# A change to a kernel

A Trainium2 kernel in raw Bass. Each change is traced through the code before it is run; then its result is given, and at the end why.

## The inputs

The reference program's inputs, by name, type and shape:

~~~text
x: float32 [8, 128, 256]
ctx_2048: float32 [8, 128, 256]
L0_attn_Wq: float32 [256, 256]
L0_attn_Wk: float32 [256, 256]
L0_attn_Wv: float32 [256, 256]
L0_attn_Wo: float32 [256, 256]
L0_xattn_ssm_kernel: float32 [16, 256]
L0_xattn_D: float32 [16]
L0_ffn_gate_W_packed: int32 [2048, 128]
L0_ffn_gate_scales: float32 [2048, 8]
L0_ffn_up_W_packed: int32 [2048, 128]
L0_ffn_up_scales: float32 [2048, 8]
L0_ffn_down_W_packed: int32 [256, 1024]
L0_ffn_down_scales: float32 [256, 64]
~~~

## The kernel

This version passes the check below. Parts that the changes do not touch are left out, as marked.

~~~python
from contextlib import ExitStack
import concourse.bass as bass
from concourse import mybir
F32, F16, BF16, I32 = mybir.dt.float32, mybir.dt.float16, mybir.dt.bfloat16, mybir.dt.int32
F8, U8 = mybir.dt.float8e4, mybir.dt.uint8
ACT = mybir.ActivationFunctionType
ALU = mybir.AluOpType
AX = mybir.AxisListType
P = 128
B = 8
D = 256
CHUNKS = D // P
H = 16
DH = D // H
HD = 8
NPAIR = 5
NSLOT = 8
DIAG = 11
YROW = 52
MLP = 2048
STEPS = MLP // D
UNITS = STEPS * 4
RW = 4
HALF = 512
EPS = 1e-5
SCALE = 1.0 / 128 ** 0.5
NEG = -1.0e30
W_GAIN = 16.0
MAX_GAIN = 8.0
DECODE_GAIN = 2.0 ** 6 * W_GAIN
UP_SCALE = 1.0 / W_GAIN
def build(nc, x_d, ctx_d, wqkv_d, wo_d, ker_d, skip_d, gu_scale_d, down_scale_d, codes_d, out_d):
    scr = nc.dram_tensor("qk_scratch", (2, 2, 2, DH, H, HALF), F16, kind="Internal").ap()
    kscr = nc.dram_tensor("kscr", (H, 384, 2), F16, kind="Internal").ap()
    ctx = ExitStack()
    with ctx:
        def sb(name, shape, dt=F32):
            return ctx.enter_context(nc.sbuf_tensor(name, shape, dt))
        def sem(name):
            return ctx.enter_context(nc.semaphore(name))
        def view(ap, dims, offset=0):
            return bass.AP(ap.tensor, ap.offset + offset, [list(ap.ap[0])] + [list(d) for d in dims])
        X = sb("X", [P, B, D])
        XN = sb("XN", [P, B, D])
# ... lines 45 to 53 left out
        KVR = 4
        KV = arena[:, 3072:5632].bitcast(F16).rearrange("p (r m s n) -> p r m s n", r=KVR, m=2, s=2)
        T = arena[:, 5632:9728].bitcast(F16).rearrange("p (h l s) -> p h l s", h=H, s=2)
        KPR = 2
# ... lines 58 to 60 left out
        Z = arena[:, 0:4096].rearrange("p (r n) -> p r n", r=2)
        spare = XN[:, :, :].rearrange("p b d -> p (b d)")
        xh32 = xTh[:, :, :].rearrange("p c t -> p (c t)").bitcast(F32)
        xl32 = xTl[:, :, :].rearrange("p c t -> p (c t)").bitcast(F32)
        SOON = 2
        def codes(j):
            return (spare[:, 0:768] if j < SOON else arena[:, 5632 + 768 * (j % 2):6400 + 768 * (j % 2)]).bitcast(I32)
        def scales(j):
            return spare[:, 768:1536] if j < SOON else arena[:, 7168 + 768 * (j % 2):7936 + 768 * (j % 2)]
        def bits(j):
            return (xh32[:, 0:384] if j < SOON else arena[:, 8704:9088]).bitcast(I32)
        def bits2(j):
            return (xl32[:, 0:768] if j < SOON else arena[:, 4608:5376]).bitcast(I32)
# ... lines 74 to 79 left out
        QK = sb("QK", [P, 2, 2, H // 2, HALF], F16)
        late = QK[:, 0].rearrange("p a b c -> p (a b c)").bitcast(F32)
        VR = 4
        val = late[:, 0:2048].rearrange("p (r t) -> p r t", r=VR)
        IR = 4
# ... lines 85 to 87 left out
        PR = 4
        PT = sb("PT", [P, PR, 4, P])
# ... lines 90 to 101 left out
        R = sb("R", [P, 2, 2 * H, HD])
# ... lines 103 to 122 left out
        psum = ctx.enter_context(nc.psum_tensor("bank", [P, 8, 512], F32))
        bank = [psum[:, i, :] for i in range(8)]
# ... lines 125 to 169 left out
        s_g, s_u = sem("s_g"), sem("s_u")
        s_gel, s_act, s_ih, s_il, s_down = sem("s_gel"), sem("s_act"), sem("s_ih"), sem("s_il"), sem("s_down")
        s_il_last = sem("s_il_last")
        s_ilv = sem("s_ilv")
        s_fin, s_out = sem("s_fin"), sem("s_out")
        block = ctx.enter_context(nc.Block())
        CONV_EARLY = 8
        EARLY = 4
        DECODE_AHEAD = 7
        WARM = (13, 2, 1)
        ORDER = ([(j, n, g) for g in range(2) for j in range(EARLY) for n in range(2)]
                 + [(j, n, g) for j in range(EARLY, STEPS) for n in range(2) for g in range(2)])
        last_of = {j: u for u, (j, _, _) in enumerate(ORDER)}
        def late_decode(u, at):
            j, rest = divmod(u - at + DECODE_AHEAD, 4)
            return [j] if rest == 0 and EARLY <= j < STEPS else []
        def lo_done(u):
            return (s_ilv, u + 1) if u < 2 * EARLY - 1 else (s_il, u - 2 * EARLY + 2)
        def conv_bank(h, lc):
            return bank[2 + (2 * h + lc) % 4] if h < CONV_EARLY else bank[6 + lc]
        def head_group(g):
            return g % 2, [4 * (g // 2) + j for j in range(4)]
        def load_codes(q, j):
            r = j % 2
            if j == 0:
                q.wait_ge(s_xt, 4)
            if j == SOON:
                for lc in range(2):
                    q.wait_ge(s_y[lc], H)
            before = j - 1 if j < SOON else j - 2
            if before >= 0:
                q.wait_ge(s_w32, 2 * (before + 1))
            q.dma_start(codes(j), codes_d[j]).then_inc(s_code[r], 16)
            q.dma_start(scales(j)[:, 0:512], bass.AP(
                gu_scale_d.tensor, gu_scale_d.offset + j * 8 * 512,
                [[512, 8], [0, 16], [1, 512]])).then_inc(s_code[r], 16)
            q.dma_start(scales(j)[:, 512:768], bass.AP(
                down_scale_d.tensor, down_scale_d.offset + j * 8 * D,
                [[D, 8], [0, 16], [1, D]])).then_inc(s_code[r], 16)
        @block.sync
        def _(sp):
            def load_x(pr, n):
                sp.dma_start(X[:, 2 * pr:2 * pr + 2 * n, :],
                             x_d[2 * pr:2 * pr + 2 * n].rearrange("b t d -> t b d")).then_inc(s_x[pr], 16)
            def load_w(w):
                sp.dma_start(wqkv32[:, :, w, :],
                             wqkv_d[w].rearrange("(c p) n -> p c n", p=P)).then_inc(s_w[w], 16)
            def load_ctx(m):
                sp.dma_start(kx[:, m], ctx_d[m]).then_inc(s_ctx[m], 16)
            def load_skip():
                sp.dma_start(taps[:, :], ker_d).then_inc(s_skip, 16)
                sp.dma_start(skip[:, :], bass.AP(skip_d.tensor, skip_d.offset,
                                                 [[1, H], [1, 1]])).then_inc(s_skip, 16)
            def store_taps():
                sp.wait_ge(s_tap, 3)
                sp.dma_start(kscr, taps16[:, :, :]).then_inc(s_kscr, 16)
            def load_toeplitz(g):
                sp.wait_ge(s_kscr, 16)
                sp.dma_start(T[:, 8 * g:8 * g + 8, :, :].rearrange("p h l s -> p h (l s)"),
                             bass.AP(kscr.tensor, kscr.offset + 2 + 8 * g * 768,
                                     [[2, P], [768, 8], [1, 2 * D]])).then_inc(s_toep[g], 16)
            def load_wo():
                sp.dma_start(wo[:, :, :], wo_d.rearrange("(c p) n -> p c n", p=P)).then_inc(s_w[3], 16)
            def fill_minus():
                sp.wait_ge(s_const, 2)
                for g in range(2):
                    for par in range(2):
                        sp.dma_start(QK[64 * par + 48:64 * par + 50, g, 1],
                                     view(minus, [[0, H // 2], [1, HALF]])).then_inc(s_minus, 16)
            def store_qk(g, k, m):
                sp.wait_ge(s_qkl, 4 * g + 2 * k + m + 1)
                for part in range(2):
                    sp.dma_start(scr[g, k, part, :, 8 * m:8 * m + 8],
                                 nat[g][k][:, m, part, :]).then_inc(s_scr[2 * g + k], 16)
            def pack_qk(g, k):
                sp.wait_ge(s_scr[2 * g + k], 64)
                for par in range(2):
                    for first, parts, row in ((0, 2, 0), (0, 1, 32)) if k == 0 else ((0, 1, 0), (0, 2, 16)):
                        src = scr[g, k, first:first + parts, :, par::2].rearrange("s d h t -> (s d) h t")
                        rows = 64 * par + row
                        sp.dma_start(QK[rows:rows + 16 * parts, g, k, :, :],
                                     src).then_inc(s_pack[g][k], 16)
            def max_rows(b):
                sp.wait_ge(s_mt, b + 1)
                for par in range(2):
                    rows = 64 * par + 48
                    sp.dma_start(QK[rows:rows + 2, b // 4, 0, :, P * (b % 4):P * (b % 4) + P],
                                 mT[H * par:H * par + H, b % 2, :]).then_inc(s_rows[b % 2], 16)
            def early_codes(j):
                load_codes(sp, j)
            load_x(0, 1)
            load_x(1, 1)
            load_skip()
            load_w(0)
            load_w(1)
            load_w(2)
            load_x(2, 2)
            load_ctx(0)
            store_taps()
            load_ctx(1)
            load_toeplitz(0)
            fill_minus()
            store_qk(0, 0, 0)
            store_qk(0, 0, 1)
            store_qk(0, 1, 0)
            store_qk(0, 1, 1)
            pack_qk(0, 0)
            pack_qk(0, 1)
            store_qk(1, 0, 0)
            load_toeplitz(1)
            early_codes(0)
            store_qk(1, 0, 1)
            store_qk(1, 1, 0)
            store_qk(1, 1, 1)
            max_rows(0)
            pack_qk(1, 0)
            max_rows(1)
            pack_qk(1, 1)
            early_codes(1)
            max_rows(2)
            load_wo()
            max_rows(3)
            early_codes(2)
            max_rows(4)
            early_codes(3)
            max_rows(5)
            max_rows(6)
            max_rows(7)
            for j in range(EARLY, STEPS):
                load_codes(sp, j)
            for b in range(0, B, 2):
                sp.wait_ge(s_fin, b + 2)
                sp.dma_start(out_d[b:b + 2].rearrange("b t d -> t b d"), XN[:, b:b + 2, :]).then_inc(s_out, 16)
            sp.wait_ge(s_out, 16 * B // 2)
        @block.gpsimd
        def _(pool):
            g_ = nc.gpsimd
            z = [0]
            def own(ins):
                z[0] += 1
                ins.then_inc(s_zero, 1)
                pool.wait_ge(s_zero, z[0])
            own(g_.memset(ident[:, :], 0.0))
            g_.affine_select(out=ident[:, :], in_=ident[:, :], compare_op=ALU.not_equal, fill=1.0, base=0,
                             pattern=[[-1, P]], channel_multiplier=1).then_inc(s_const, 1)
            own(g_.memset(nhalf[:, :], -0.5))
            own(g_.memset(eps[:, :], EPS))
            g_.memset(minus, -MAX_GAIN).then_inc(s_const, 1)
            def rstds(ln, n0, n):
                if ln == 0:
                    own(g_.tensor_scalar(veps[:, n0:n0 + n], mv[:, n0:n0 + n, 1], EPS, None, ALU.add))
                    g_.tensor_tensor(rstd[:, n0:n0 + n], veps[:, n0:n0 + n], nhalf[:, n0:n0 + n],
                                     ALU.pow).then_inc(s_rstd[ln], n)
                else:
                    own(g_.tensor_tensor(rstd[:, n0:n0 + n], veps[:, n0:n0 + n], nhalf[:, n0:n0 + n], ALU.pow))
                    g_.tensor_scalar(shift[:, n0:n0 + 1], mv[:, n0:n0 + 1, 0], rstd[:, n0:n0 + 1], -1.0,
                                     ALU.mult, ALU.mult).then_inc(s_rstd[ln], 1)
            def rstd_x(n0, n):
                pool.wait_ge(s_mv[0], n0 + n)
                rstds(0, n0, n)
            def make_ones():
                g_.memset(vaug[:, :, :, DH:DH + 1], 1.0).then_inc(s_const, 1)
            rstd_x(0, 2)
            make_ones()
            rstd_x(2, 2)
            rstd_x(4, 4)
            half = [slice(0, 64), slice(64, P)]
            for m, keep, base in ((above, ALU.is_ge, 0), (below, ALU.is_ge, -1)):
                sign = 1 if m is above else -1
                own(g_.memset(m[:, :], 0.0))
                for rows in half:
                    own(g_.affine_select(out=m[rows, :], in_=m[rows, :], compare_op=keep, fill=NEG, base=base,
                                         pattern=[[-sign, 65]], channel_multiplier=sign))
            own(g_.memset(identb[:, :], 0.0))
            g_.affine_select(out=identb[:, :], in_=identb[:, :], compare_op=ALU.not_equal, fill=1.0, base=0,
                             pattern=[[-1, P]], channel_multiplier=1).then_inc(s_const, 1)
            def products(h):
                m = 1
                if h >= KPR:
                    pool.wait_ge(s_kvl[1], h - KPR + 1)
                a = kx[:, m, :, h, :]
                g_.tensor_tensor(
                    view(kvp[:, h % KPR, m, :], [[40, B], [8, NPAIR], [1, HD]]),
                    view(a, [[12 * H, B], [0, NPAIR], [1, HD]]),
                    view(a, [[12 * H, B], [1, NPAIR], [1, HD]]), ALU.mult).then_inc(s_kv[1], 1)
            def kv_lo(h):
                pool.wait_ge(s_kvh, h + 1)
                g_.tensor_tensor(KV[:, h % KVR, 1, 1, :], kvp[:, h % KPR, 1, :], KV[:, h % KVR, 1, 0, :],
                                 ALU.subtract).then_inc(s_kvl[1], 1)
            pool.wait_ge(s_ctx[1], 16)
            for h in range(KPR):
                products(h)
            own(g_.memset(later[:, :], 1.0))
            g_.affine_select(out=later[:, :], in_=later[:, :], compare_op=ALU.is_gt, fill=0.0, base=0,
                             pattern=[[-1, P]], channel_multiplier=1).then_inc(s_const, 1)
            own(g_.memset(guard[:, :], 0.0))
            own(g_.affine_select(out=guard[:, :], in_=guard[:, :], compare_op=ALU.not_equal, fill=NEG,
                                 base=-(P - 1), pattern=[[0, 1]], channel_multiplier=1))
            own(g_.memset(identh[:, :], 0.0))
            g_.affine_select(out=identh[:, :], in_=identh[:, :], compare_op=ALU.not_equal, fill=1.0, base=0,
                             pattern=[[-1, P]], channel_multiplier=1).then_inc(s_const, 1)
            def max_pieces(b):
                r = b % 2
                pool.wait_ge(s_mhi, b + 1)
                hi = view(mp[:, r], [[16, 2], [4, 2], [1, 4]])
                lo = view(mp[:, r], [[16, 2], [4, 2], [1, 4]], 8)
                by_half = [[4, 2], [8, 2], [1, 4]]
                g_.tensor_tensor(lo, view(ms[:, r], by_half), hi, ALU.subtract).then_inc(s_mch, 1)
            def conv_products(b, lc):
                r = b % 2
                if lc == 0:
                    pool.wait_ge(s_qx, b + 1)
                    if b >= 2:
                        pool.wait_ge(s_r, 2 * (b - 1))
                if b == 0:
                    pool.wait_ge(s_ys[lc], 2 * H)
                rows, convolved, q = 1024 * lc, YROW * (B * lc + b), 16 * H * lc
                every = [2 * B * YROW, H]
                g_.tensor_tensor(view(Z[:, r], [[64, H], [1, NPAIR], [NSLOT, HD]], rows),
# ... lines 389 to 393 left out
            def decode_scale(j, nib):
                if nib == 0:
                    pool.wait_ge(s_bits, 5 * j + 5)
                    pool.wait_ge(s_code[j % 2], 48 * (j // 2 + 1))
                    if j == 0:
                        pool.wait_ge(s_v, B)
                    else:
                        pool.wait_ge(s_ffl, j)
                g_.tensor_tensor(W32[:, nib, :], bits(j)[:, 192 * nib:192 * nib + 192].bitcast(F8),
                                 scales(j), ALU.mult).then_inc(s_w32, 1)
            def act_lo(u):
                pool.wait_ge(s_ih, u + 1)
                if u >= IR:
                    pool.wait_ge(s_down, u - IR + 1)
                g_.tensor_tensor(il[:, u % IR], val[:, u % VR], ih[:, u % IR], ALU.subtract).then_inc(s_il, 1)
            def rstd_cross(b):
                pool.wait_ge(s_veps[1], b + 1)
                rstds(1, b, 1)
            def rstd_ffn(b):
                pool.wait_ge(s_veps[2], b + 1)
                rstds(2, b, 1)
# ... lines 415 to 491 left out
            rstd_ffn(7)
            for u in range(2 * EARLY - 1, UNITS - 1):
                for nib in range(2):
                    for j in late_decode(u, 1 + nib):
# ... lines 496 to 498 left out
        def _(sc):
            s_ = nc.scalar
            def weight_hi(w):
                sc.wait_ge(s_w[w], 16)
                s_.activation(wqkvh[:, :, w, :], wqkv32[:, :, w, :], ACT.Copy).then_inc(s_wh, 1)
            def x_hi(pr):
                sc.wait_ge(s_xt, pr + 1)
                s_.activation(xTh[:, :, 256 * pr:256 * pr + 256].rearrange("p c (b t) -> p b c t", b=2),
                              bank[pr % 2][:, :].rearrange("p (b c t) -> p b c t", b=2, c=2),
                              ACT.Copy).then_inc(s_xth, 1)
            def q_hi(g, n):
                sc.wait_ge(s_qk, 4 * g + n + 1)
                s_.activation(nat[g][n // 2][:, n % 2, 0, :], bank[2 + n][:, :],
                              ACT.Copy).then_inc(s_qkh, 1)
            def v_out(b):
                sc.wait_ge(s_v, b + 1)
                s_.activation(vaug[:, b, :, 0:DH],
                              bank[6 + b % 2][:, 0:D].rearrange("p (h d) -> p h d", h=H),
                              ACT.Copy).then_inc(s_vs, 1)
            def kv_hi(h):
                for m in range(2):
                    sc.wait_ge(s_kv[m], h + 1)
                    if h >= KVR:
                        sc.wait_ge(s_y[m], h - KVR + 1)
                s_.activation(KV[:, h % KVR, :, 0, :], kvp[:, h % KPR, :, :], ACT.Copy).then_inc(s_kvh, 1)
            def conv_out(h, lc):
                sc.wait_ge(s_y[lc], h + 1)
                s_.activation(view(Ys[:, h, lc], [[YROW, B], [DIAG, NPAIR], [1, HD]]),
                              conv_bank(h, lc)[:, 0:320].rearrange("p (b d m) -> p b d m", b=B, d=NPAIR),
                              ACT.Copy).then_inc(s_ys[lc], 1)
                s_.activation(view(Ys[:, h, lc], [[YROW, B], [DIAG, 3], [1, 3]], HD),
                              view(conv_bank(h, lc)[:, 0:320], [[40, B], [HD, 3], [1, 3]], HD + 5),
                              ACT.Copy).then_inc(s_ys[lc], 1)
            def max_hi(b):
                sc.wait_ge(s_ms, b + 1)
                if b >= 2:
                    sc.wait_ge(s_mpt, b - 1)
                s_.activation(view(mp[:, b % 2], [[16, 2], [4, 2], [1, 4]]),
                              view(ms[:, b % 2], [[4, 2], [8, 2], [1, 4]]), ACT.Copy).then_inc(s_mhi, 1)
                exp_max(b)
            def exp_max(b):
                sc.wait_ge(s_ms, b + 1)
                if b >= 4:
                    sc.wait_ge(s_och, 4 * (b - 4) + 1)
                s_.activation(em[:, b % 4, :], ms[:, b % 2], ACT.Exp, scale=-SCALE * MAX_GAIN).then_inc(s_em, 1)
            def probs(b, p):
                n = 2 * b + p
                sc.wait_ge(s_stt, n + 1)
                if n >= 2:
                    sc.wait_ge(s_pv, 2 * (n - 1))
                s_.activation(PT[:, 2 * (n % 2):2 * (n % 2) + 2].rearrange("p g h t -> p g (h t)"), psum[:, 2:4, :],
                              ACT.Exp, scale=SCALE).then_inc(s_exp, 1)
            def pv_out(b):
                sc.wait_ge(s_pv, 4 * b + 4)
                if b >= 2:
                    sc.wait_ge(s_tok, b - 1)
                else:
                    sc.wait_ge(s_scr[3], 64)
                s_.activation(pvs[:, b % 2, :], bank[4 + b % 2][:, :], ACT.Copy).then_inc(s_pvs, 1)
            def w_hi_step(j):
                sc.wait_ge(s_w32, 2 * (j + 1))
                if j == 0:
                    for n in range(3):
                        sc.wait_ge(s_scr[n], 64)
                if j == 2:
                    sc.wait_ge(s_wl, 3)
                if j >= RW:
                    sc.wait_ge(s_down, last_of[j - RW] + 1)
                s_.activation(Wh[j % RW], W32[:, :, :], ACT.Copy, scale=DECODE_GAIN).then_inc(s_ffh, 1)
            def act_hi(u):
                sc.wait_ge(s_act, u + 1)
                if u >= IR:
                    sc.wait_ge(s_down, u - IR + 1)
                s_.activation(ih[:, u % IR], val[:, u % VR], ACT.Copy).then_inc(s_ih, 1)
            def gate_gelu(u):
                if u == 0:
                    sc.wait_ge(s_s, 2 * B)
                    sc.wait_ge(s_stt, 2 * B)
                sc.wait_ge(s_g, u + 1)
                if u >= VR:
                    sc.wait_ge(*lo_done(u - VR))
                s_.activation(val[:, u % VR], bank[2 * (u % 2)][:, :], ACT.Gelu_apprx_tanh,
                              scale=1.0 / W_GAIN).then_inc(s_gel, 1)
            def ln_eps(ln, b):
                sc.wait_ge(s_mv[ln], b + 1)
                s_.activation(veps[:, b:b + 1], mv[:, b, 1:2], ACT.Identity, bias=eps[:, 0:1]).then_inc(s_veps[ln], 1)
            def ln_apply(ln, b):
                sc.wait_ge(s_x1 if ln == 1 else s_x2, b + 1)
                sc.wait_ge(s_rstd[ln], b + 1)
                if ln == 1 and b == 0:
                    sc.wait_ge(s_w32, 2 * SOON)
                s_.activation(XN[:, b, :], X[:, b, :], ACT.Identity, bias=shift[:, b:b + 1],
                              scale=rstd[:, b:b + 1]).then_inc(s_xn[ln], 1)
            def take_heads(b):
                sc.wait_ge(s_ot, b + 1)
                if b >= 2:
                    sc.wait_ge(s_proj, b - 1)
                s_.activation(oT[:, b % 2], bank[7][:, 0:D].rearrange("p (c t) -> p c t", c=2),
                              ACT.Copy).then_inc(s_ott, 1)
            def take_out(b):
                sc.wait_ge(s_proj, b + 1)
                s_.activation(X[:, b, :], bank[7][:, 0:D], ACT.Copy).then_inc(s_x1, 1)
            def take_max(b):
                sc.wait_ge(s_mpt, b + 1)
                if b >= 2:
                    sc.wait_ge(s_rows[b % 2], 32 * (b // 2))
                s_.activation(mT[:, b % 2, :], bank[7][0:2 * H, 0:P],
                              ACT.Copy).then_inc(s_mt, 1)
            def take_query(b):
                sc.wait_ge(s_qt, b + 1)
                if b >= 2:
                    sc.wait_ge(s_z, 4 * (b - 2) + 4)
                s_.activation(view(qx[:, b % 2], [[16, 2 * H], [HD, 2], [1, HD]]),
                              view(bank[6][:, :], [[HD, 2 * H], [0, 2], [1, HD]]),
                              ACT.Copy).then_inc(s_qx, 1)
            def take_ffn(b):
                sc.wait_ge(s_yt, b + 1)
                s_.activation(xTh[:, :, P * b:P * b + P],
                              bank[7][:, 0:D].rearrange("p (c t) -> p c t", c=2),
                              ACT.Copy).then_inc(s_yth, 1)
            def decode_hi(j):
                w_hi_step(j)
# ... lines 621 to 735 left out
            ln_apply(1, 2)
            max_hi(7)
            take_out(3)
            probs(5, 0)
            take_max(6)
            ln_eps(2, 0)
            take_query(2)
            pv_out(4)
            ln_eps(1, 3)
            ln_apply(2, 0)
            probs(5, 1)
            ln_apply(1, 3)
            take_max(7)
            probs(6, 0)
            pv_out(5)
            take_ffn(0)
            probs(6, 1)
            take_query(3)
            ln_eps(2, 1)
            take_heads(4)
            probs(7, 0)
            ln_apply(2, 1)
            take_out(4)
            take_heads(5)
            ln_eps(1, 4)
            pv_out(6)
            take_ffn(1)
            ln_eps(2, 2)
            probs(7, 1)
            ln_apply(1, 4)
            take_out(5)
            ln_apply(2, 2)
            take_query(4)
            take_heads(6)
            pv_out(7)
            take_ffn(2)
            take_out(6)
            ln_eps(2, 3)
            take_heads(7)
            ln_eps(1, 5)
            ln_apply(2, 3)
            take_out(7)
            ln_apply(1, 5)
            take_ffn(3)
            take_query(5)
            ln_eps(1, 6)
            gate_gelu(0)
            ln_apply(1, 6)
            ln_eps(2, 4)
            gate_gelu(1)
            act_hi(0)
            ln_eps(1, 7)
            decode_hi(3)
            act_hi(1)
            gate_gelu(2)
            ln_apply(1, 7)
            take_query(6)
            gate_gelu(3)
            ln_eps(2, 5)
            ln_apply(2, 4)
            take_query(7)
            take_ffn(4)
            act_hi(2)
            act_hi(3)
            gate_gelu(4)
            gate_gelu(5)
            ln_eps(2, 6)
            act_hi(4)
            gate_gelu(6)
            ln_apply(2, 5)
            act_hi(5)
            take_ffn(5)
            ln_apply(2, 6)
            ln_eps(2, 7)
            take_ffn(6)
            ln_apply(2, 7)
            gate_gelu(7)
            take_ffn(7)
            act_hi(6)
            for u in range(2 * EARLY, UNITS):
                gate_gelu(u)
                act_hi(u - 1)
                for j in late_decode(u, 3):
                    w_hi_step(j)
            act_hi(UNITS - 1)
        @block.vector
        def _(ve):
            v_ = nc.vector
            def ln_stats(ln, b):
                v_.bn_stats(out=stats[:, b, :], in_=X[:, b, :]).then_inc(s_st[ln], 1)
                ve.wait_ge(s_st[ln], b + 1)
                v_.bn_aggr(out=mv[:, b, :], in_=stats[:, b, :]).then_inc(s_mv[ln], 1)
            def stats_x(b):
                if b in (0, 2, 4):
                    ve.wait_ge(s_x[b // 2], 16)
                ln_stats(0, b)
            def apply_x(b):
                ln_apply(0, b, 2 * (b // 2) + 2 if b < 4 else B)
            def ln_apply(ln, b, n):
                ve.wait_ge(s_rstd[ln], n)
                v_.tensor_scalar(XN[:, b, :], X[:, b, :], mv[:, b, 0:1], rstd[:, b:b + 1],
                                 ALU.subtract, ALU.mult).then_inc(s_xn[ln], 1)
            def x_lo(pr):
                ve.wait_ge(s_xth, pr + 1)
                v_.tensor_tensor(xTl[:, :, 256 * pr:256 * pr + 256].rearrange("p c (b t) -> p b c t", b=2),
                                 bank[pr % 2][:, :].rearrange("p (b c t) -> p b c t", b=2, c=2),
                                 xTh[:, :, 256 * pr:256 * pr + 256].rearrange("p c (b t) -> p b c t", b=2),
                                 ALU.subtract).then_inc(s_xtl, 1)
            def weight_lo(w):
                ve.wait_ge(s_wh, w + 1)
                v_.tensor_tensor(wqkvl[:, :, w, :], wqkv32[:, :, w, :], wqkvh[:, :, w, :],
                                 ALU.subtract).then_inc(s_wl, 1)
            def q_lo(g, n):
                ve.wait_ge(s_qkh, 4 * g + n + 1)
                v_.tensor_tensor(nat[g][n // 2][:, n % 2, 1, :], bank[2 + n][:, :],
                                 nat[g][n // 2][:, n % 2, 0, :], ALU.subtract).then_inc(s_qkl, 1)
            def products(h):
                if h == 0:
                    ve.wait_ge(s_ctx[0], 16)
                if h >= KPR:
                    ve.wait_ge(s_kvl[0], h - KPR + 1)
                a = kx[:, 0, :, h, :]
                v_.tensor_tensor(view(kvp[:, h % KPR, 0, :], [[40, B], [8, NPAIR], [1, HD]]),
                                 view(a, [[12 * H, B], [0, NPAIR], [1, HD]]),
                                 view(a, [[12 * H, B], [1, NPAIR], [1, HD]]), ALU.mult).then_inc(s_kv[0], 1)
            def kv_lo(h):
                ve.wait_ge(s_kvh, h + 1)
                v_.tensor_tensor(KV[:, h % KVR, 0, 1, :], kvp[:, h % KPR, 0, :], KV[:, h % KVR, 0, 0, :],
                                 ALU.subtract).then_inc(s_kvl[0], 1)
            def split_taps():
                ve.wait_ge(s_skip, 32)
                v_.tensor_tensor(taps[:, 128:129], taps[:, 128:129], skip[:, :], ALU.add).then_inc(s_tap, 1)
                ve.wait_ge(s_tap, 1)
                v_.tensor_copy(out=taps16[:, :, 0], in_=taps[:, :]).then_inc(s_tap, 1)
                ve.wait_ge(s_tap, 2)
                v_.tensor_tensor(taps16[:, :, 1], taps[:, :], taps16[:, :, 0], ALU.subtract).then_inc(s_tap, 1)
            def pair_max(b, p):
                n = 2 * b + p
                if p == 0 and b >= 2:
                    ve.wait_ge(s_mch, b - 1)
                ve.wait_ge(s_s, n + 1)
                v_.tensor_reduce(mx[:, b % 2, 8 * p:8 * p + 8],
                                 psum[:, 0:2, :].rearrange("p g (h t) -> p (g h) t", h=4),
                                 AX.X, ALU.max).then_inc(s_max, 1)
                if p == 1:
                    ve.wait_ge(s_max, n + 1)
                    if b == 0:
                        ve.wait_ge(s_const, 6)
                    if b >= 2:
                        ve.wait_ge(s_em, b - 1)
                    v_.tensor_scalar(ms[:, b % 2], mx[:, b % 2], guard[:, 0:1], 1.0 / MAX_GAIN,
                                     ALU.max, ALU.mult).then_inc(s_ms, 1)
            def normalise(b):
                ve.wait_ge(s_suf, b + 1)
                ve.wait_ge(s_em, b + 1)
                v_.tensor_tensor(tail[:, :, :], bank[6][:, 0:272].rearrange("p (h d) -> p h d", h=H),
                                 view(em[:, b % 4, :], [[1, H], [0, DH + 1]]), ALU.mult).then_inc(s_och, 1)
                ve.wait_ge(s_och, 4 * b + 1)
                ve.wait_ge(s_tok, b + 1)
                attended = bank[4 + b % 2][:, :]
                v_.tensor_tensor(view(attended, [[32, H], [1, DH + 1]]), tail[:, :, :],
                                 view(attended, [[32, H], [1, DH + 1]]), ALU.add).then_inc(s_och, 1)
                ve.wait_ge(s_och, 4 * b + 2)
                v_.reciprocal(rec[:, :], view(attended, [[32, H]], DH)).then_inc(s_och, 1)
                ve.wait_ge(s_och, 4 * b + 3)
                v_.tensor_tensor(o_sb[:, b % 2, :].rearrange("p (h d) -> p h d", h=H),
                                 view(attended, [[32, H], [1, DH]]),
                                 view(rec[:, :], [[1, H], [0, DH]]), ALU.mult).then_inc(s_och, 1)
            def codes_split(j):
                ve.wait_ge(s_code[j % 2], 48 * (j // 2 + 1))
                if j == 0:
                    ve.wait_ge(s_v, B)
                t = bits2(j)
                v_.tensor_copy(out=t[:, 192:384].bitcast(U8),
                               in_=view(codes(j).bitcast(U8), [[4, 768]], 0)).then_inc(s_bits, 1)
                ve.wait_ge(s_bits, 5 * j + 1)
                v_.tensor_scalar(t[:, 384:576], t[:, 192:384], 0x07070707, 2, ALU.bitwise_and,
                                 ALU.logical_shift_left).then_inc(s_bits, 1)
                v_.tensor_scalar(t[:, 576:768], t[:, 192:384], 2, 0x1C1C1C1C, ALU.logical_shift_right,
                                 ALU.bitwise_and).then_inc(s_bits, 1)
            def codes_join(j):
                t = bits2(j)
                v_.tensor_scalar(t[:, 0:192], t[:, 192:384], 4, None,
                                 ALU.logical_shift_left).then_inc(s_bits, 1)
                ve.wait_ge(s_bits, 5 * j + 4)
                if j >= 1:
                    ve.wait_ge(s_w32, 2 * j)
                v_.scalar_tensor_tensor(out=bits(j), in0=t[:, 0:384], scalar=-0x7F7F7F80, in1=t[:, 384:768],
                                        op0=ALU.bitwise_and, op1=ALU.bitwise_or).then_inc(s_bits, 1)
            def w_lo(j):
                ve.wait_ge(s_ffh, j + 1)
                v_.scalar_tensor_tensor(out=Wl[j % RW].rearrange("p a b -> p (a b)"),
                                        in0=W32[:, :, :].rearrange("p a b -> p (a b)"), scalar=DECODE_GAIN,
                                        in1=Wh[j % RW].rearrange("p a b -> p (a b)"),
                                        op0=ALU.mult, op1=ALU.subtract).then_inc(s_ffl, 1)
            def sum_slots(b, half):
                ve.wait_ge(s_z, 4 * b + 2 * half + 2)
                if half == 0 and b >= 2:
                    ve.wait_ge(s_rt, b - 1)
                v_.tensor_reduce(R[:, b % 2, H * half:H * half + H],
                                 view(Z[:, b % 2], [[NSLOT, H * HD], [1, NSLOT]], 1024 * half),
                                 AX.X, ALU.add).then_inc(s_r, 1)
            def gate_up(u):
                ve.wait_ge(s_gel, u + 1)
                ve.wait_ge(s_u, u + 1)
                v_.scalar_tensor_tensor(out=val[:, u % VR], in0=bank[2 * (u % 2) + 1][:, :], scalar=UP_SCALE,
                                        in1=val[:, u % VR], op0=ALU.mult, op1=ALU.mult).then_inc(s_act, 1)
            def act_lo(u):
                ve.wait_ge(s_ih, u + 1)
                if u >= IR:
                    ve.wait_ge(s_down, u - IR + 1)
                v_.tensor_tensor(il[:, u % IR], val[:, u % VR], ih[:, u % IR], ALU.subtract).then_inc(s_ilv, 1)
            def stats_ffn(b):
                ve.wait_ge(s_rt, b + 1)
                v_.tensor_tensor(X[:, b, :], X[:, b, :], bank[6][:, 0:D], ALU.add).then_inc(s_x2, 1)
                ve.wait_ge(s_x2, b + 1)
                ln_stats(2, b)
            def stats_cross(b):
                ve.wait_ge(s_x1, b + 1)
                ln_stats(1, b)
            def ffn_lo(b):
                ve.wait_ge(s_yth, b + 1)
                v_.tensor_tensor(xTl[:, :, P * b:P * b + P],
                                 bank[7][:, 0:D].rearrange("p (c t) -> p c t", c=2),
                                 xTh[:, :, P * b:P * b + P], ALU.subtract).then_inc(s_ytl, 1)
            def decode_codes(j):
                codes_split(j)
                codes_join(j)
# ... lines 964 to 1041 left out
            pair_max(5, 0)
            normalise(1)
            pair_max(5, 1)
            stats_cross(0)
            decode_codes(2)
            w_lo(1)
            stats_cross(1)
            pair_max(6, 0)
            normalise(2)
            sum_slots(0, 0)
            pair_max(6, 1)
            stats_cross(2)
            normalise(3)
            pair_max(7, 0)
            sum_slots(0, 1)
            pair_max(7, 1)
            stats_ffn(0)
            stats_cross(3)
            sum_slots(1, 0)
            decode_codes(3)
            sum_slots(1, 1)
            normalise(4)
            stats_ffn(1)
            ffn_lo(0)
            sum_slots(2, 0)
            sum_slots(2, 1)
            normalise(5)
            stats_cross(4)
            sum_slots(3, 0)
            stats_ffn(2)
            ffn_lo(1)
            normalise(6)
            w_lo(2)
            sum_slots(3, 1)
            ffn_lo(2)
            normalise(7)
            stats_ffn(3)
            stats_cross(5)
            sum_slots(4, 0)
            ffn_lo(3)
            sum_slots(4, 1)
            stats_cross(6)
            stats_ffn(4)
            gate_up(0)
            stats_cross(7)
            sum_slots(5, 0)
            gate_up(1)
            sum_slots(5, 1)
            act_lo(0)
            gate_up(2)
            stats_ffn(5)
            act_lo(1)
            sum_slots(6, 0)
            w_lo(3)
            gate_up(3)
            sum_slots(6, 1)
            gate_up(4)
            ffn_lo(4)
            gate_up(5)
            stats_ffn(6)
            act_lo(2)
            sum_slots(7, 0)
            sum_slots(7, 1)
            act_lo(3)
            stats_ffn(7)
            act_lo(4)
            ffn_lo(5)
            act_lo(5)
            ffn_lo(6)
            ffn_lo(7)
            gate_up(6)
            gate_up(7)
            act_lo(6)
            for u in range(2 * EARLY, UNITS):
                for j in late_decode(u, 0):
                    codes_split(j)
                for j in late_decode(u, 1):
                    codes_join(j)
                for j in late_decode(u, 4):
                    w_lo(j)
                gate_up(u)
            ve.wait_ge(s_ih, UNITS)
            v_.tensor_tensor(il[:, (UNITS - 1) % IR], val[:, (UNITS - 1) % VR], ih[:, (UNITS - 1) % IR],
                             ALU.subtract).then_inc(s_il_last, 1)
            for b in range(B):
                if b in (0, 4, 6):
                    ve.wait_ge(s_down, UNITS - 1 + b // 4 + b // 6)
                v_.scalar_tensor_tensor(out=XN[:, b, :], in0=bank[4 + b // 2][:, D * (b % 2):D * (b % 2) + D],
                                        scalar=1.0 / W_GAIN, in1=X[:, b, :],
                                        op0=ALU.mult, op1=ALU.add).then_inc(s_fin, 1)
        @block.tensor
        def _(pe):
            t_ = nc.tensor
            mmul = t_.matmul
            pe.wait_ge(s_const, 1)
            def keep_busy(n):
                for _ in range(n):
                    mmul(bank[7][:, 0:P], ident[:, :], ident[:, :], start=True, stop=True)
            def transpose_x(pr):
                if pr < 2:
                    keep_busy(WARM[pr])
                for b in (2 * pr, 2 * pr + 1):
                    pe.wait_ge(s_xn[0], b + 1)
                    if pr >= 2 and b % 2 == 0:
                        pe.wait_ge(s_xtl, pr - 1)
                    for c in range(2):
                        last = t_.transpose(bank[pr % 2][:, 256 * (b % 2) + P * c:256 * (b % 2) + P * c + P],
                                            XN[:, b, P * c:P * c + P], ident[:, :])
                last.then_inc(s_xt, 1)
            def three(out, ah, al, bh, bl, chunks):
                n = 0
                for c in chunks:
                    for a, w in ((ah, bh), (ah, bl), (al, bh)):
                        ins = mmul(out, a(c), w(c), start=(n == 0), stop=(n == 3 * len(chunks) - 1))
                        n += 1
                return ins
            def project_qk(n, t0, t1):
                k, m = n // 2, n % 2
                return three(bank[2 + n][:, t0 % HALF:t0 % HALF + t1 - t0],
                             lambda c: wqkvh[:, c, k, P * m:P * m + P], lambda c: wqkvl[:, c, k, P * m:P * m + P],
                             lambda c: xTh[:, c, t0:t1], lambda c: xTl[:, c, t0:t1], range(2))
            def qk_pair(n, pr):
                if pr == 0:
                    if n == 0:
                        keep_busy(WARM[2])
                    pe.wait_ge(s_xtl, 1)
                    pe.wait_ge(s_wl, n // 2 + 1)
                    project_qk(n, 0, 256)
                else:
                    pe.wait_ge(s_xtl, 2)
                    project_qk(n, 256, 512).then_inc(s_qk, 1)
            def qk_half(n):
                pe.wait_ge(s_xtl, 4)
                pe.wait_ge(s_qkl, n + 1)
                project_qk(n, HALF, 2 * HALF).then_inc(s_qk, 1)
            def project_v(b):
                pe.wait_ge(s_xtl, b // 2 + 1)
                if b == 0:
                    pe.wait_ge(s_wl, 3)
                if b >= 2:
                    pe.wait_ge(s_vs, b - 1)
                three(bank[6 + b % 2][:, 0:D],
                      lambda c: xTh[:, c, P * b:P * b + P], lambda c: xTl[:, c, P * b:P * b + P],
                      lambda c: wqkvh[:, c, 2, :], lambda c: wqkvl[:, c, 2, :], range(2)).then_inc(s_v, 1)
            reader = {6: (s_vs, B), 7: (s_vs, B)}
            def take(n, last_reader, count):
                pe.wait_ge(*reader[n])
                reader[n] = (last_reader, count)
            def convolve(h, lc):
                if h == 0 and lc == 0:
                    pe.wait_ge(s_qkl, 8)
                if h >= CONV_EARLY:
                    take(6 + lc, s_ys[lc], 2 * h + 2)
                elif h >= 2:
                    pe.wait_ge(s_ys[lc], 2 * (h - 1))
                out = conv_bank(h, lc)[:, 0:320]
                if lc == 0:
                    if h % 8 == 0:
                        pe.wait_ge(s_toep[h // 8], 16)
                    pe.wait_ge(s_kvl[0], h + 1)
                    for n, (s, r) in enumerate(((0, 0), (1, 0), (0, 1))):
                        last = mmul(out, T[:, h, 0:P, s], KV[:, h % KVR, 0, r, :], start=(n == 0), stop=(n == 2))
                    last.then_inc(s_y[0], 1)
                else:
                    pe.wait_ge(s_kvl[0], h + 1)
                    for n, (s, r) in enumerate(((0, 0), (1, 0), (0, 1))):
                        mmul(out, T[:, h, P:2 * P, s], KV[:, h % KVR, 0, r, :], start=(n == 0), stop=False)
                    pe.wait_ge(s_kvl[1], h + 1)
                    for n, (s, r) in enumerate(((0, 0), (1, 0), (0, 1))):
                        last = mmul(out, T[:, h, 0:P, s], KV[:, h % KVR, 1, r, :], start=False, stop=(n == 2))
                    last.then_inc(s_y[1], 1)
            half = [slice(0, 64), slice(64, P)]
            def fill_masked(banks, transposed):
                dark, first = (half[1], 0) if transposed else (half[0], 64)
                for par in range(2):
                    rows = half[par]
                    mmul(view(banks[par][dark, :], [[P, 4], [1, 64]], first), identb[rows, rows],
                         view(above[rows, :], [[0, 4], [0, 64]], 64), start=True, stop=True, skip_group_check=True)
# ... lines 1220 to 1225 left out
                        first, n = (64 * c, P - 64 * c) if transposed else (0, 64 + 64 * c)
                        for par in range(2):
                            rows = slice(64 * par, 64 * par + rows_used)
                            mmul(banks[par][half[c], P * j + first:P * j + first + n],
                                 QK[rows, b // 4, mine, pair, batch + 64 * c:batch + 64 * c + 64],
                                 QK[rows, b // 4, other, pair, batch + first:batch + first + n], start=(j == 0), stop=False,
                                 skip_group_check=True)
                m, cut = (below, 1) if transposed else (above, 0)
                for c in range(2):
                    for par in range(2):
                        rows = half[par]
                        last = mmul(view(banks[par][half[c], :], [[P, 4], [1, 64]], 64 * c), identb[rows, rows],
                                    view(m[rows, :], [[0, 4], [1, 64]], cut), start=False, stop=True,
                                    skip_group_check=True)
                return last
            def scores(b, p):
                n = 2 * b + p
                if n == 0:
                    pe.wait_ge(s_xtl, 4)
                    pe.wait_ge(s_const, 4)
                    fill_masked(bank[0:2], False)
                else:
                    pe.wait_ge(s_max, n)
                quadrants(bank[0:2], False, 48, b, p).then_inc(s_s, 1)
            def scores_t(b, p):
                n = 2 * b + p
                if n == 0:
                    for lc in range(2):
                        pe.wait_ge(s_ys[lc], 2 * CONV_EARLY)
                    pe.wait_ge(s_minus, 64)
                    fill_masked(bank[2:4], True)
                else:
                    pe.wait_ge(s_exp, n)
                quadrants(bank[2:4], True, 50, b, p).then_inc(s_stt, 1)
            def attend(b, g):
                n = 4 * b + g
                pe.wait_ge(s_exp, n // 2 + 1)
                if g == 0:
                    if b == 0:
                        pe.wait_ge(s_vs, B)
                        pe.wait_ge(s_const, 6)
                    if b >= 2:
                        pe.wait_ge(s_och, 4 * (b - 2) + 4)
                for j in range(4):
                    last = mmul(bank[4 + b % 2][32 * j:32 * j + DH + 1, P * g:P * g + P], vaug[:, b, 4 * g + j, :],
                                PT[:, n % PR, j, :], start=True, stop=True)
                last.then_inc(s_pv, 1)
            def gate_and_up(u):
                j, nib, g = ORDER[u]
                if u == 0:
                    pe.wait_ge(s_max, 2 * B)
                    pe.wait_ge(s_exp, 2 * B)
                if (j, nib) == (0, 0):
                    pe.wait_ge(s_ytl, 4 * g + 4)
                pe.wait_ge(s_ffl, j + 1)
                for w, (out, signal) in enumerate(((bank[2 * (u % 2)], s_g), (bank[2 * (u % 2) + 1], s_u))):
                    if u >= 2:
                        pe.wait_ge(s_gel if w == 0 else s_act, u - 1)
                    col = slice(256 * w + P * nib, 256 * w + P * nib + P)
                    three(out[:, :],
                          lambda c: Wh[j % RW][:, c, col], lambda c: Wl[j % RW][:, c, col],
                          lambda c: xTh[:, c, HALF * g:HALF * g + HALF],
                          lambda c: xTl[:, c, HALF * g:HALF * g + HALF], range(2)).then_inc(signal, 1)
            def down(u):
                j, nib, g = ORDER[u]
                if (j, nib) == (0, 0):
                    if g == 0:
                        pe.wait_ge(s_och, 4 * B)
                    else:
                        pe.wait_ge(s_x1, B)
                        pe.wait_ge(s_qx, B)
                        pe.wait_ge(s_ytl, B)
                if u < UNITS - 1:
                    pe.wait_ge(*lo_done(u))
                else:
                    pe.wait_ge(s_il_last, 1)
                for tt in range(4):
                    b = 4 * g + tt
                    out = bank[4 + b // 2][:, D * (b % 2):D * (b % 2) + D]
                    t = slice(P * tt, P * tt + P)
                    for n, (a, w) in enumerate(((ih, Wh), (ih, Wl), (il, Wh))):
                        last = mmul(out, a[:, u % IR, t], w[j % RW][:, nib, 512:768],
                                    start=((j, nib) == (0, 0) and tt % 2 == 0 and n == 0),
                                    stop=((j, nib) == (STEPS - 1, 1) and n == 2),
                                    skip_group_check=True)
                    if tt == 3 or tt == 1 and u == UNITS - 1:
                        last.then_inc(s_down, 1)
            def row_scores(b, p):
                if p == 0 and b % 4 == 0:
                    for k in range(2):
                        pe.wait_ge(s_pack[b // 4][k], 64)
                scores(b, p)
            def key_scores(b, p):
                if p == 0:
                    pe.wait_ge(s_rows[b % 2], 32 * (b // 2 + 1))
                scores_t(b, p)
            def add_cross(b):
                take(6, s_x2, b + 1)
                pe.wait_ge(s_r, 2 * b + 2)
                for c in range(2):
                    last = t_.transpose(bank[6][:, P * c:P * c + P],
                                        R[:, b % 2, H * c:H * c + H, :].rearrange("p h i -> p (h i)"), ident[:, :])
                last.then_inc(s_rt, 1)
            def turn_heads(b):
                take(7, s_ott, b + 1)
                pe.wait_ge(s_och, 4 * b + 4)
                for c in range(2):
                    last = t_.transpose(bank[7][:, P * c:P * c + P], o_sb[:, b % 2, P * c:P * c + P],
                                        ident[:, :])
                last.then_inc(s_ot, 1)
            def turn_max(b):
                take(7, s_mt, b + 1)
                pe.wait_ge(s_mch, b + 1)
                mmul(bank[7][0:2 * H, 0:P], mp[:, b % 2, :], identh[:, :], start=True, stop=True).then_inc(s_mpt, 1)
            def turn_query(b):
                take(6, s_qx, b + 1)
                pe.wait_ge(s_xn[1], b + 1)
                for c in range(2):
                    last = t_.transpose(bank[6][:, P * c:P * c + P], XN[:, b, P * c:P * c + P], ident[:, :])
                last.then_inc(s_qt, 1)
            def turn_values(b):
                pe.wait_ge(s_pvs, b + 1)
                for g in range(4):
                    last = t_.transpose(bank[4 + b % 2][:, P * g:P * g + P], pvs[:, b % 2, P * g:P * g + P],
                                        ident[:, :])
                last.then_inc(s_tok, 1)
                take(6, s_och, 4 * b + 1)
                mmul(bank[6][:, 0:272], later[:, :], vaug[:, b, :, :],
                     start=True, stop=True).then_inc(s_suf, 1)
            def project_out(b):
                take(7, s_x1, b + 1)
                pe.wait_ge(s_ott, b + 1)
                if b == 0:
                    pe.wait_ge(s_w[3], 16)
                mmul(bank[7][:, 0:D], ident[:, :], X[:, b, :], start=True, stop=False)
                for c in range(2):
                    last = mmul(bank[7][:, 0:D], oT[:, b % 2, c, :], wo[:, c, :], start=False, stop=(c == 1))
                last.then_inc(s_proj, 1)
            def turn_ffn(b):
                take(7, s_ytl, b + 1)
                pe.wait_ge(s_xn[2], b + 1)
                for c in range(2):
                    last = t_.transpose(bank[7][:, P * c:P * c + P], XN[:, b, c::2], ident[:, :])
                last.then_inc(s_yt, 1)
            transpose_x(0)
            transpose_x(1)
            qk_pair(0, 0)
            qk_pair(1, 0)
            qk_pair(2, 0)
            qk_pair(3, 0)
            qk_pair(0, 1)
            qk_pair(1, 1)
            qk_pair(2, 1)
            project_v(0)
            transpose_x(2)
            transpose_x(3)
            qk_pair(3, 1)
            project_v(1)
            qk_half(0)
            qk_half(1)
            qk_half(2)
            qk_half(3)
            project_v(2)
            project_v(3)
            project_v(4)
            convolve(0, 0)
            convolve(0, 1)
            convolve(1, 0)
            convolve(1, 1)
            convolve(2, 0)
            convolve(2, 1)
# ... lines 1397 to 1558 left out
            down(5)
            for u in range(2 * EARLY, UNITS):
                gate_and_up(u)
                down(u - 2)
            down(UNITS - 2)
            down(UNITS - 1)
def kernel(x, ctx_2048, L0_attn_Wq, L0_attn_Wk, L0_attn_Wv, L0_attn_Wo, L0_xattn_ssm_kernel, L0_xattn_D,
           L0_ffn_gate_W_packed, L0_ffn_gate_scales, L0_ffn_up_W_packed, L0_ffn_up_scales,
# ... lines 1567 to 1570 left out
    def arr(a):
        return np.asarray(a)
    def regroup(a, axis):
        a = arr(a)
        a = np.moveaxis(a, axis, 0)
        a = a.reshape(2, 4, 2, DH, D).transpose(0, 2, 1, 3, 4).reshape(D, D)
        return np.moveaxis(a, 0, axis)
    keys = arr(ctx_2048).transpose(2, 0, 1).reshape(2, P, B, H, HD)[:, ::-1]
    keys = np.concatenate([keys, keys[..., :4]], axis=-1)
    def dims_first(a):
        return arr(a).reshape(D, 2, H // 2, DH).transpose(0, 1, 3, 2).reshape(D, D)
# ... lines 1582 to 1585 left out
    def by_step(rows):
        k = rows.shape[1]
        return rows.reshape(STEPS, P, 2, k).transpose(0, 3, 2, 1).reshape(STEPS, k, 2 * P)
# ... lines 1589 to 1597 left out
    for name, a in named:
        a = np.ascontiguousarray(a)
        arrays[f"in_{name}"] = a
        args.append(nc.dram_tensor(f"in_{name}", a.shape, mybir.dt.from_np(a.dtype), kind="ExternalInput").ap())
    out = nc.dram_tensor("out", (B, P, D), F32, kind="ExternalOutput").ap()
# ... lines 1603 to 1606 left out
~~~

## The check

Each version is built for the chip and then run in the instruction-level simulator with its race detector on. The run must end, and the outputs must be finite and agree with the reference within bounds. A version can fail by a data race, a semaphore race, a deadlock, NaN or inf, wrong values, a read of memory that it has not written, or a refusal by the build. The simulator fills memory that was never written with NaN and refuses most reads of bytes that still belong to an earlier tile.

## Change 1, to the kernel above

~~~diff
--- before.py
+++ after.py
@@ -297,10 +297,10 @@
             max_rows(7)
             for j in range(EARLY, STEPS):
                 load_codes(sp, j)
-            for b in range(0, B, 2):
-                sp.wait_ge(s_fin, b + 2)
-                sp.dma_start(out_d[b:b + 2].rearrange("b t d -> t b d"), XN[:, b:b + 2, :]).then_inc(s_out, 16)
-            sp.wait_ge(s_out, 16 * B // 2)
+            for b, n in ((0, 2), (2, 2), (4, 2), (6, 1), (7, 1)):
+                sp.wait_ge(s_fin, b + n)
+                sp.dma_start(out_d[b:b + n].rearrange("b t d -> t b d"), XN[:, b:b + n, :]).then_inc(s_out, 16)
+            sp.wait_ge(s_out, 16 * 5)
         @block.gpsimd
         def _(pool):
             g_ = nc.gpsimd
@@ -1124,8 +1124,8 @@
             v_.tensor_tensor(il[:, (UNITS - 1) % IR], val[:, (UNITS - 1) % VR], ih[:, (UNITS - 1) % IR],
                              ALU.subtract).then_inc(s_il_last, 1)
             for b in range(B):
-                if b in (0, 4, 6):
-                    ve.wait_ge(s_down, UNITS - 1 + b // 4 + b // 6)
+                if b in (0, 4, 6, 7):
+                    ve.wait_ge(s_down, UNITS - 1 + (b >= 4) + (b >= 6) + (b == 7))
                 v_.scalar_tensor_tensor(out=XN[:, b, :], in0=bank[4 + b // 2][:, D * (b % 2):D * (b % 2) + D],
                                         scalar=1.0 / W_GAIN, in1=X[:, b, :],
                                         op0=ALU.mult, op1=ALU.add).then_inc(s_fin, 1)
@@ -1308,7 +1308,7 @@
                                     start=((j, nib) == (0, 0) and tt % 2 == 0 and n == 0),
                                     stop=((j, nib) == (STEPS - 1, 1) and n == 2),
                                     skip_group_check=True)
-                    if tt == 3 or tt == 1 and u == UNITS - 1:
+                    if tt == 3 or tt >= 1 and u == UNITS - 1:
                         last.then_inc(s_down, 1)
             def row_scores(b, p):
                 if p == 0 and b % 4 == 0:
~~~

### Trace

**Step 1. The hunks.**
- Sync: the output stores go from four pairs of batches to `((0, 2), (2, 2), (4, 2), (6, 1), (7, 1))`. They touch `XN`, `out_d`, `s_fin` and `s_out`; the final wait becomes `16 * 5`.
- Vector: the closing loop waits at b in (0, 4, 6, 7) with new thresholds. It touches `s_down`, banks 4 to 7, `X` and `XN`.
- Tensor: `down` increments `s_down` on `tt >= 1` instead of `tt == 1` (plus `tt == 3`) in the last unit. It touches `s_down` only; the matmuls are unchanged.

**Step 2. Output stores.** `sp.wait_ge(s_fin, b + n)` gives thresholds 2, 4, 6, 7, 8. The vector loop increments `s_fin` once per b, in order, so s_fin ≥ 7 means b = 0..6 are written and s_fin ≥ 8 means all are. The store for (6, 1) reads `XN[:, 6:7, :]`, and while it runs the vector engine may write `XN[:, 7, :]`. Those are different bytes: 256 fp32 columns each, at 1536 and 1792. The shapes are `[1, P, D]` rearranged to `[P, 1, D]` on the `out_d` side and `[P, 1, D]` on the `XN` side, which agree.

**Step 3. The final count.** Five DMAs at 16 each make 80, and `sp.wait_ge(s_out, 16 * 5)` asks for 80. Only the full total is waited for, so which DMA lands first does not matter: no partial threshold can be met by another store's increments. This hunk closes.

**Step 4. Count of `s_down`.** `ORDER` has 8 entries for g = 0 (four j, two n), 8 for g = 1, then 16 for j = 4..7, so UNITS = 32. The last entries are u = 28: (7, 0, 0), u = 29: (7, 0, 1), u = 30: (7, 1, 0), u = 31: (7, 1, 1). Units 0..30 increment once each, at tt == 3, which gives 31. At u = 31 the increments are at tt = 1, 2, 3, giving 32, 33, 34. Does any wait ask for more than 34? The vector thresholds are:
- b = 0: 31 + 0 + 0 + 0 = 31.
- b = 4: 31 + 1 = 32.
- b = 6: 31 + 1 + 1 = 33.
- b = 7: 31 + 1 + 1 + 1 = 34.

The maximum equals the total, so nothing hangs there. The other users are `s_down >= u - IR + 1`, at most 28 for u = 31, and `last_of[j - RW] + 1`, at most last_of[3] + 1 = 16. Both lie in the range where each unit still gives exactly one increment. All increments come from one engine, whose matmuls complete in program order by the Trainium skill's page on TensorE, so no value is ambiguous. The deadlock and semaphore-race questions close.

**Step 5. Data meant by each threshold.** At u = 31, g = 1, so `b = 4 * g + tt` gives b = 4, 5, 6, 7 for tt = 0..3. `out = bank[4 + b // 2][:, D * (b % 2):...]` gives:
- tt = 0: bank 6, columns 0 to 255.
- tt = 1: bank 6, columns 256 to 511.
- tt = 2: bank 7, columns 0 to 255.
- tt = 3: bank 7, columns 256 to 511.

s_down = 31 covers u = 30 (g = 0), the last writer of banks 4 and 5, so b = 0..3 read final sums while the tensor engine is on banks 6 and 7. s_down = 32 covers tt = 0 and 1, so b = 4 and 5 read bank 6 in full while the tensor engine moves to bank 7. s_down = 33 covers tt = 2, so b = 6 has its own final values. s_down = 34 covers tt = 3 for b = 7. By bytes, each read sees its last addition.

**Step 6. What does the tensor engine do while b = 6 is read?** After tt = 2 increments `s_down` to 33, `down(UNITS - 1)` goes straight on to tt = 3. Its three matmuls `mmul(out, a[:, u % IR, t], w[j % RW][:, nib, 512:768], ...)` write bank 7, columns 256 to 511, all 128 partitions. The only waits in `down` stand above the tt loop, so nothing holds tt = 3 back until the vector engine has read b = 6.

On the vector side, b = 6 waits for 33 only, then runs `v_.scalar_tensor_tensor(... in0=bank[4 + b // 2][:, D * (b % 2):...])` with bank 7, columns 0 to 255, all 128 partitions. The wait for 34 comes after it, at b = 7.

So a TensorE write and a VectorE read of bank 7 are unordered, in all four quadrants. The columns are disjoint. Does that save it? The Trainium skill's PSUM page says not: two engines on one bank and quadrant collide even at disjoint columns, the hardware does not arbitrate, and its rule is to guard PSUM by bank and quadrant and not by address.

**Step 7. Could timing or another edge order them?** The vector engine passes b = 4 and b = 5 first, each over 256 fp32 columns from PSUM, which may well take longer than the six matmuls of tt = 2 and tt = 3. So on a typical schedule the write may be over before the read begins. That is a tendency, not an order: if the vector engine reached b = 6 at the moment of 33, the three matmuls would still be in flight. No semaphore goes between tt = 3 and b = 6, and a detector that follows orderings sees none.

Before the change, b = 6 waited for 31 + 6 // 4 + 6 // 6 = 33, and 33 was then the increment at tt = 3. The split after tt == 1 fell exactly on the edge between banks 6 and 7. The changed split falls inside bank 7.

**Step 8. Remaining places.** `start` and `stop` are untouched; at tt = 2 the third matmul carries stop, and tt = 3 has no start, so no `has_written` bit is cleared under b = 6 and the values stay right if no collision occurs. The operands of the vector instruction are unchanged: one PSUM input, one SBUF input. No space grows. The omitted lines do not come between these last instructions: the end of `down` and the vector closing loop are printed.

**Step 9. Weighing.** Counts, values, stores and operands hold. One fault remains: b = 6 reads bank 7 on the vector engine with nothing ordering it against the tensor engine's tt = 3 writes to the same bank and quadrants. It is absent as an ordering on every schedule, although its overlap in time is only possible. The doubt is whether a detector looking at bytes alone would let disjoint columns through. The forecast is a race reported as a PSUM bank conflict.

Verdict before the run: it fails with a data race (chance of passing: 14 in 100).

### Result

The version failed with a data race.

~~~text
PsumBankConflict: PSUM bank conflict (core 0): DVE READ(bank) and the earlier PE WRITE(bank) both use PSUM bank 7, partitions 0-31, and nothing orders them: the earlier instruction is PE instruction #1972 and engine DVE is only synchronized with PE instructions through #1969.
Prior Instruction I-4335 :  PE Matmult out=[dt.float32@bank_set+3840:[[4096, 128], [1, 256]]] in=[dt.float16@Wb_set+2816:[[6144, 128], [1, 256]], dt.float16@QK_set+8064:[[16384, 128], [1, 128]]] start_tensor_calc=False stop_tensor_calc=True tile_size=(128, 128) tile_position=(0, 0)  update:S[s_down]++1
Current Instruction I-1902 : DVE TensorScalarPtr wait:S[s_down]>=33 out=[dt.float32@XN_set+1536:[[2048, 128], [1, 256]]] in=[dt.float32@bank_set+3584:[[4096, 128], [1, 256]], 0.0625, dt.float32@X_set+1536:[[2048, 128], [1, 256]]] op0=AluOpType.mult reverse0=False op1=AluOpType.add reverse1=False apply_transpose=False is_tensor_scalar_addr=False is_scalar_tensor_tensor=True is_tensor_tensor_scan=False negate_second_output=False  update:S[s_fin]++1
~~~

## Trying a fix

Step 6 found it: the DVE read at `bank_set+3584` is b = 6, holding only `s_down` >= 33, so synchronized through PE #1969; #1972 is the tt = 3 write to bank 7. The b = 6 wait must cover 34, the last write there.

~~~diff
--- before.py
+++ after.py
@@ -1126,5 +1126,5 @@
             for b in range(B):
                 if b in (0, 4, 6, 7):
-                    ve.wait_ge(s_down, UNITS - 1 + (b >= 4) + (b >= 6) + (b == 7))
+                    ve.wait_ge(s_down, UNITS - 1 + (b >= 4) + 2 * (b >= 6))
                 v_.scalar_tensor_tensor(out=XN[:, b, :], in0=bank[4 + b // 2][:, D * (b % 2):D * (b % 2) + D],
                                         scalar=1.0 / W_GAIN, in1=X[:, b, :],
~~~

The thresholds become 31, 32, 34 and 34, so b = 6 follows the last matmul into bank 7, while b = 4 and 5 still start once bank 6 is complete. The total of `s_down` is 34, so neither wait can hang; the one at b = 7 is only redundant. The single-batch stores for b = 6 and 7 stay. The remaining risk is a fault in those stores that the conflict hid, but their counts of 7, 8 and 80 hold. Chance of passing: 95 in 100.

The patched version passed the check.

The run confirms that 34 at b = 6 cures the fault; the patched version was not run on a chip. It gives up one overlap that the change sought, reading b = 6 beside the tt = 3 matmuls, while the single-batch stores stay. The increment at tt = 2 now serves no threshold of its own. The passing run covers the store hunk too, though no run tested it alone. No other printed place needs mending.

## Why change 1 failed

The deciding rule is that two engines may not use one PSUM bank and quadrant unordered, even at disjoint columns; the Trainium skill's PSUM page states it. Before the change the count of 33 came at tt = 3, after the last write to bank 7, and protected b = 6. By that page overlapping accesses on a chip raise `PSUM_COLLISION`, and the reader mostly gets wrong data. Whether the two overlap in time here was not tried on a chip.

The trace in hindsight. The forecast was right. Step 6 decided it: the waits of `down` stand above the tt loop and b = 6 asks only for 33. Step 5 supplied the numbers, 33 for tt = 2 and 34 for tt = 3.

The failing result settles the doubt of step 9: disjoint columns are not let through, because the accesses are judged by bank and quadrant, here bank 7 and partitions 0-31. The patched version's pass bears out the closed counts of steps 2 to 4, with 34 as the largest `s_down` threshold and 80 for `s_out`.

To carry over. When a completion increment is split more finely so that a reader can start earlier, check that no write left unordered after the threshold on which a reader starts goes to the PSUM bank and quadrants that it reads. Disjoint columns of one bank and quadrant do not make unordered accesses by two engines safe, whether they read or write.
